# A change to a kernel

A Trainium2 kernel in raw Bass. Each change is traced through the code before it is run; then its result is given, and at the end why.

## The inputs

From the reference program:

~~~python
kernel_name = 'mk_cond_resid_d4_seqx_r4_9c0c0f'
~~~

The reference program's inputs, by name, type and shape:

~~~text
x: float32 [32, 64, 512]
itok_B_1_198: int32 [32]
itok_B_0_3: int32 [32]
itok_B_0_6: int32 [32]
itok_Bx257_0_4111: int32 [32, 257]
itok_B_37_3939: int32 [32]
L0_cond_weights: float32 [200, 64, 64]
L1_cond_W_base: float32 [512, 512]
L1_cond_Wt: float32 [512, 512]
L1_cond_A: float32 [4, 16, 512]
L1_cond_B_w: float32 [4, 512, 16]
L1_cond_Wp: float32 [512, 512]
L1_cond_scaling: float32 [4]
L2_cond_W: float32 [512, 512]
L2_cond_A: float32 [8, 16, 512]
L2_cond_Bm: float32 [8, 512, 16]
L2_cond_scalings: float32 [8]
L3_cond_Wq: float32 [512, 512]
L3_cond_Wk: float32 [256, 512]
L3_cond_Wv: float32 [256, 512]
L3_cond_Wo: float32 [512, 512]
L3_cond_q_norm_scale: float32 [64]
L3_cond_k_norm_scale: float32 [64]
L3_cond_k_blocks: float32 [4112, 4, 16, 64]
L3_cond_v_blocks: float32 [4112, 4, 16, 64]
~~~

## The kernel

This version passes the check below. Parts that the changes do not touch are left out, as marked.

~~~python
from contextlib import ExitStack
import numpy as np
import concourse.bass as bass
from concourse import mybir
F32 = mybir.dt.float32
F32R = mybir.dt.float32r
ARENA = 26880
I32 = mybir.dt.int32
U32 = mybir.dt.uint32
ALU = mybir.AluOpType
ACT = mybir.ActivationFunctionType
AX = mybir.AxisListType
NB, T, D, HD = 32, 64, 512, 64
# ... lines 14 to 31 left out
def _columns(table, widths):
    at = 0
    for name, w in widths:
        table[name] = (at, at + w)
        at += w
    return at
NCF = _columns(CF, [("ident", 128), ("band", 320), ("iotac", 256), ("la", 160), ("lb", 160), ("iota16", 16),
                    ("eps", 1), ("inv", 32), ("t", 1), ("e", 1), ("e64", 1), ("m16", 1), ("val", 1), ("m16b", 1), ("valb", 1)])
NCI = _columns(CI, [("cond", 16), ("kvtok", 16), ("idx1", 32), ("idx2", 32), ("kvall", 32), ("kvw", 1),
                    ("c", 1), ("b257", 1)])
# ... lines 42 to 53 stand in the diff
        if G == 1:
            front += [(("io",), 4), (("spA",), 6), (("spB",), 7), (("bw",), 5)]
        for p in range(4 * G, 4 * G + 4):
            front += [(("kv", p), 4 + p % 4)]
            if p == 5:
                front += [(("kill",), 3)]
        if G < NG - 1:
            front += [(("x1", G + 1, fc), fc) for fc in range(4)]
        front += [(("q", p), p % 4 + (4 if G < NG - 1 else 0)) for p in range(4 * G, 4 * G + 4)]
# ... lines 63 to 74 left out
    table, times = {}, [0] * 8
    for key, bank in front:
        table[key] = (bank, times[bank])
        times[bank] += 1
    for banks, uses in (((0, 1), score + [("f", NPAIR - 1)]), ((4, 5, 6, 7), turned), ((2,), outs), ((3,), wide)):
        for i, key in enumerate(uses):
            bank = banks[i % len(banks)]
            table[key] = (bank, times[bank])
# ... lines 83 to 96 stand in the diff
    ctx = ExitStack()
    with ctx:
        S = {name: ctx.enter_context(nc.semaphore("s_" + name)) for name in SEMS}
        def sb(name, shape, dt=F32):
            return ctx.enter_context(nc.sbuf_tensor(name, shape, dt))
        psum = [ctx.enter_context(nc.psum_tensor(f"ps{i}", [128, 512], F32)) for i in range(8)]
        PS = _banks()
        def at_(*key):
            return psum[PS[key][0]]
        def bank(*key):
            return S[f"b{PS[key][0]}"]
        def out_of(*key):
            return S[f"b{PS[key][0]}"], PS[key][1] + 1
        cf = sb("cf", [128, NCF])
        ci = sb("ci", [128, NCI], I32)
        fs = sb("fs", [128, NFS])
        def c(name, p0=0, p1=128):
            a, b = CF[name]
            return cf[p0:p1, a:b]
# ... lines 116 to 118 left out
        def f(name, p0=0, p1=128):
            a, b = FS[name]
            return fs[p0:p1, a:b]
        ident = c("ident")
# ... lines 123 to 125 left out
        cache = nc.sbuf_base
        KVo = sb("KVo", [128, RO, 4, 512])
        at = sb("at", [128, 4, 64])
        bt = sb("bt", [128, 4, 64])
        mk1 = sb("mk1", [128, 32])
        mk2 = sb("mk2", [128, 32])
        w0i = sb("w0i", [128, 16], I32)
        sq = sb("sq", [128, 2, 512])
        yy = sb("yy", [128, 512])
        t1 = sb("t1", [128, 512])
# ... lines 136 to 138 left out
        nt = sb("nt", [128, 2, 512])
        nq = sb("nq", [128, 2, 512])
# ... lines 141 to 143 left out
        io = sb("io", [128, 2, 32], U32)
# ... lines 145 to 155 left out
        d12 = halves("d12", 0, [128, 4, 512])
        x1 = halves("x1", 4096, [128, 4, 512])
        x3 = halves("x3", 8192, [128, 4, 512])
        wkv = halves("wkv", 12288, [128, 4, 512])
        u1 = halves("u1", 16384, [128, 4, 128])
        u12 = halves("u12", 17408, [128, 4, 128])
        v12 = halves("v12", 18432, [128, 512])
        vu = halves("vu", 19456, [128, 128])
        v2 = halves("v2", 19712, [128, 512])
        zs = place("zs", 20736, [128, 512], F32R)
        z2 = halves("z2", 21248, [128, 512])
        v1T = place("v1T", 22272, [128, 4, 128])
        wq = halves("wq", 22784, [128, 4, 512])
        wor = [place("wora", 0, [128, 2, 512]), place("worb", 6656, [128, 2, 512])]
        wo = halves("wo", 1024, [128, 4, 512])
# ... lines 171 to 185 left out
        wt = x3T[:, :, 1024:1536]
        wp = slot(0)
# ... lines 188 to 190 left out
        d2r = slot(2)
        last = slot(3).rearrange("p a n -> p (a n)")
        w0 = last[:, 0:1024].rearrange("p (a b n) -> p a b n", a=2, b=4)
        u2r = last[:, 1024:1536].rearrange("p (k n) -> p k n", k=4)
        v2r = last[:, 1536:2048]
# ... lines 196 to 198 left out
        tmq = slot(2).rearrange("p a n -> p (a n)")
        E = tmp[0:32, 0:672].rearrange("p (i b) -> p i b", b=32)
        r336 = tmp[0:32, 672:1008]
        w336 = tmp[0:32, 1008:1344]
        CA = tmp[:, 1344:1504]
        CB = tmp[0:32, 1504:1664]
        MA = nc.alloc_sbuf_tensor_at("MA", [128, 672], F32R, offset=cache + 4 * 4096)
        MB = nc.alloc_sbuf_tensor_at("MB", [32, 672], F32R, offset=cache + 4 * 4768)
        idx = x3T[:, 3, 512:1024]
        rows = tmp[0:32, 1664:1920]
        win = tmq[0:32, 1344:1664]
        wine = tmq[0:32, 1664:1984]
        small = sb("small", [128, 160])
        ti = sb("ti", [128, 24], I32)
        blk = sb("blk", [32, 21], I32)
        kvf = small[:, 0:1]
        rf = small[:, 1:2]
        oh = small[0:32, 2:18]
        blkf = small[0:32, 18:39]
        bwA = small[:, 39:40]
        bwB = small[0:32, 40:41]
        tA = small[:, 41:57]
        vA = small[:, 57:73]
        gA = small[:, 73:89]
# ... lines 223 to 231 stand in the diff
        QJ = [("q", p, 8 * (p // 4) + p % 4 + 4) for p in PAIRS]
        LATE = (12, 13, 14, 15)
        def late_part(b):
            a, part_ = divmod(b - 2, 4)
            return (LATE[a], part_) if 0 <= a < 4 else (None, 0)
        def pair_out(b):
            p, u = divmod(b - 3, 2)
            return (p, u) if 0 <= p < NPAIR else (None, 0)
        ALL = slice(None)
        def part(t, *ix):
# ... lines 242 to 249 stand in the diff
            def empty(*key):
                b, n = PS[key]
                if n:
                    pe.wait_ge(S[f"b{b}"], n)
                return psum[b]
            def three(ps, w, x, start, stop):
                mm(ps, w[1], x[0], start=start, stop=False)
                mm(ps, w[0], x[1], start=False, stop=False)
                return mm(ps, w[0], x[0], start=False, stop=stop)
            def layer0(G):
                pe.wait_ge(S["x"], 16 * (G + 1))
                pe.wait_ge(S["w0"], G + 1)
                for fc in range(4):
                    ps = empty("x1", G, fc)
                    for p in range(4):
                        ins = mm(ps[:, p * 128:(p + 1) * 128], xs[:, p, fc * 128:(fc + 1) * 128], w0[:, G % 2, p, :],
# ... lines 266 to 287 stand in the diff
                    for i in range(4):
                        ps = empty("d12", i) if j == 0 else at_("d12", i)
# ... lines 290 to 307 stand in the diff
                    ins = mm(ps[:, 0:128], v1T[:, j, :], u2r[:, j, :], start=(j == 0), stop=(j == 3))
                ins.then_inc(S["vu"])
# ... lines 310 to 316 stand in the diff
                ins.then_inc(S["z1"])
                ps = empty("z2", G)
                if G == 0:
                    pe.wait_ge(*out_of("u12"))
                for k in range(4):
                    three(ps[:, :], part(u12, ALL, k, ALL), part(x1, ALL, k, ALL), k == 0, False)
            def ranks_low(G):
                ps = at_("z2", G)
                if G == 0:
                    pe.wait_ge(S["vuc"], 1)
# ... lines 327 to 341 stand in the diff
                if G == 0 and o == 0:
                    pe.wait_ge(S["v12c"], 1)
                mm(ps[:, :], v12[1][:, C], zs[:, :], start=False, stop=False)
                mm(ps[:, :], v12[0][:, C], zs[:, :], start=False, stop=False)
            def second(G, o):
                C = slice(o * 128, o * 128 + 128)
                if o == 0:
                    if G == 0:
                        pe.wait_ge(S["v2c"], 1)
                    pe.wait_ge(S["z2c"], G + 1)
                three(at_("x3", G, o)[:, :], part(v2, ALL, C), part(z2, ALL, ALL), False, True).then_inc(S["x3"])
            def kv(p):
                G = p // 4
                C = slice((p % 4) * 128, (p % 4) * 128 + 128)
# ... lines 356 to 367 left out
                ins.then_inc(S["kv"])
            def q(p):
                C = slice((p % 4) * 128, (p % 4) * 128 + 128)
# ... lines 371 to 374 left out
            def qt(p):
# ... lines 376 to 381 left out
                ins.then_inc(S["qt"])
            def index_old():
# ... lines 384 to 387 left out
                ins.then_inc(S["io"])
            def index_spread():
# ... lines 390 to 396 left out
                mm(ps[0:32, 8:9], E[:, 20, :], ones[:, 0:1], start=True, stop=True).then_inc(S["bw"])
            def index_kill():
                pe.wait_ge(S["cross"], 1)
                ps = empty("kill")
                mm(ps[:, 0:16], CA[:, 0:128], vA, start=True, stop=False)
                mm(ps[:, 0:16], CB[:, 0:128], vB, start=False, stop=True)
                mm(ps[0:32, 16:32], CA[:, 128:160], vA, start=True, stop=False)
                mm(ps[0:32, 16:32], CB[:, 128:160], vB, start=False, stop=True).then_inc(S["kill"])
# ... lines 405 to 416 stand in the diff
                ps = empty("winT")
                for j in range(2):
                    tr(ps[:, j * 32:(j + 1) * 32], wine[:, j * 128:(j + 1) * 128], i32)
                tr(ps[0:64, 64:96], wine[:, 256:320], i32).then_inc(S["winT"])
            pe.wait_ge(S["plain"], 1)
            for w in (512, 512, 256):
                mm(psum[0][:, 0:w], nt[:, 0, 0:128], nt[:, 0, 0:w], start=True, stop=True)
# ... lines 424 to 445 stand in the diff
                if G == 0:
                    pe.wait_ge(S["wkv"], 1)
                if G == 1:
                    index_old()
                    index_spread()
                for p in range(4 * G, 4 * G + 4):
                    kv(p)
# ... lines 453 to 456 left out
                if G == 0:
                    pe.wait_ge(S["wqc"], 1)
# ... lines 459 to 475 left out
            def scores(j):
                b, gp = j // 2, j % 2
                p, h = b // 2, b % 2
                if j % 4 == 0:
                    pe.wait_ge(*out_of("qt", p))
                pe.wait_ge(*out_of("kt", b, gp))
                ps = (empty("s", 2 * j), empty("s", 2 * j + 1))
                C = slice(gp * 256 + h * 128, gp * 256 + h * 128 + 128)
# ... lines 484 to 494 left out
            def values(j):
# ... lines 496 to 503 left out
                for c_, val in enumerate(vals):
                    for g2 in range(2):
                        g = 2 * gp + g2
                        m = 2 * j + (g2 if c_ < 2 else 1)
                        ins = mm(ps[g2 * 64:g2 * 64 + 64, gp * 128:gp * 128 + 128], val[:, g * 64:g * 64 + 64],
                                 PT[:, m % RT, c_ * 128:(c_ + 1) * 128], start=(c_ == 0), stop=(c_ == 2),
                                 skip_group_check=True)
# ... lines 511 to 557 left out
        def _(act):
            copy = nc.scalar.copy
            def x1c(G):
                for fc in range(4):
                    act.wait_ge(S["x1"], 4 * G + fc + 1)
                    copy(x1[0][:, fc, :], at_("x1", G, fc)[:, :]).then_inc(S["x1h"])
            def square(kind, p, i):
                w = 256 if kind == "k" else 512
                act.wait_ge(S["kv" if kind == "k" else "q"], p + 1)
                if i >= 2:
                    act.wait_ge(S["ssum"], i - 1)
                nc.scalar.square(sq[:, i % 2, 0:w], at_("kv" if kind == "k" else "q", p)[:, 0:w]).then_inc(S["sq"])
            def aside(p):
                act.wait_ge(S["q"], p + 1)
                copy(qraw[p - LATE[0]][:, :], at_("q", p)[:, :]).then_inc(bank("q", p))
            def root(kind, p, i):
                act.wait_ge(S["ssum"], i + 1)
                r = ss[:, i % 4, 0:4 if kind == "k" else 8]
                nc.scalar.activation(r, r, ACT.Sqrt, bias=c("eps")).then_inc(S["root"])
            def new_v(p):
                act.wait_ge(S["turned"], p + 1)
                if p >= 2:
                    act.wait_ge(S[f"n{p % 2}"], 16 * (p // 2))
                copy(nt[:, p % 2, 256:512], at_("kv", p)[:, 256:512]).then_inc(bank("kv", p))
# ... lines 582 to 592 stand in the diff
            act.wait_ge(S["wqr"], 16)
            for k in range(4):
                copy(wq[0][:, k, :], wqr[:, k, :]).then_inc(S["wqh"])
            act.wait_ge(S["ang"], 1)
            nc.scalar.activation(sc[:, 0, :], sq[:, 0, :], ACT.Sin)
            nc.scalar.activation(sc[:, 1, :], yy[:, :], ACT.Sin).then_inc(S["sincos"])
            act.wait_ge(S["sincos"], 1)
            def split_wo(i):
                act.wait_ge(S[f"wor{i}"], 16)
                copy(wo[0][:, 2 * i, :], wor[i][:, 0, :])
                copy(wo[0][:, 2 * i + 1, :], wor[i][:, 1, :]).then_inc(S["woh"])
            for G in range(NG):
                for o in range(4):
                    act.wait_ge(S["x3"], 4 * G + o + 1)
                    copy(x3[0][:, o, :], at_("x3", G, o)[:, :]).then_inc(S["x3h"])
                    copy(x3T[:, o, G * 512:(G + 1) * 512], at_("x3", G, o)[:, :]).then_inc(bank("x3", G, o))
# ... lines 609 to 628 left out
            def qtc(p):
                act.wait_ge(S["qt"], p + 1)
                if p >= RQ:
                    act.wait_ge(S["s"], 8 * (p - RQ) + 8)
                if p == 1:
                    act.wait_ge(S["wo"], 2)
                copy(qT[:, p % RQ, :], at_("qt", p)[:, :]).then_inc(bank("qt", p))
# ... lines 636 to 686 left out
        def _(dve):
            v = nc.vector
            steps = [0]
            def mark(ins):
                steps[0] += 1
                ins.then_inc(S["vstep"])
                return steps[0]
            def step(ins):
                dve.wait_ge(S["vstep"], mark(ins))
# ... lines 696 to 699 left out
            def go(chain, n):
                for _ in range(n):
                    next(chain, None)
            v.memset(nt[:, 0, :], 1.0).then_inc(S["plain"])
            def with_identity(k):
# ... lines 705 to 708 left out
                v.tensor_tensor(o2, o2, ident, ALU.add).then_inc(S["d12i"])
            dve.wait_ge(S["id"], 16)
            with_identity(0)
            dve.wait_ge(S["ci"], 16)
# ... lines 713 to 715 left out
            v.tensor_tensor(w0i[:, :], w0i[:, :], cint("c").to_broadcast([128, 16]), ALU.add).then_inc(S["w0i"])
            v.tensor_tensor(ti[:, 2:3], ti[:, 0:1], cint("b257"), ALU.add).then_inc(S["ti"])
            for k in range(1, 4):
                with_identity(k)
                if k == 1:
                    cleared = mark(v.memset(w0[:, :, :, :], 0.0))
                    v.memset(ones[:, :], 1.0).then_inc(S["ones"])
            dve.wait_ge(S["cf"], 16)
            dve.wait_ge(S["vstep"], cleared)
# ... lines 725 to 729 left out
            def blockdiag(G):
                dve.wait_ge(S[f"stage{G}"], 64)
                if G >= 2:
                    dve.wait_ge(S["x1"], 4 * (G - 2) + 4)
                for h in range(2):
                    a = slice(h * 64, h * 64 + 64)
                    idb = c("ident", h * 64, h * 64 + 64)[:, a]
                    ins = v.tensor_tensor(w0[a, G % 2, :, a], stage(G)[a, :, :],
                                          idb.unsqueeze(1).to_broadcast([64, 4, 64]), ALU.add)
                ins.then_inc(S["w0"])
            def low_half(t, ix, src):
                return v.tensor_tensor(t[1][ix], src, t[0][ix], ALU.subtract)
            def x1l(G):
                for fc in range(4):
                    dve.wait_ge(S["x1h"], 4 * G + fc + 1)
                    low_half(x1, (ALL, fc, ALL), at_("x1", G, fc)[:, :]).then_inc(bank("x1", G, fc))
            def lows(high, t, raw):
                for k in range(4):
                    dve.wait_ge(S[high], k + 1)
                    ins = v.tensor_tensor(t[1][:, k, :], raw[:, k, :], t[0][:, k, :], ALU.subtract)
                return ins
            dve.wait_ge(S["fs"], 16)
            for n, nm in enumerate(("qs", "ks")):
                s2 = f(nm).rearrange("p (a b) -> p a b", a=2)
                v.tensor_scalar(gg[:, 2 * n, :, :], s2, 1.0, 8.0, ALU.add, ALU.mult)
# ... lines 755 to 767 stand in the diff
                    yield from lag(v.tensor_scalar(m_, n_, MAGIC, None, ALU.add))
                    yield from lag(v.tensor_scalar(n_, m_, -MAGIC, None, ALU.add))
                    yield from lag(v.scalar_tensor_tensor(dst, n_, -C1, A, ALU.mult, ALU.add))
                    yield from lag(v.scalar_tensor_tensor(m_, n_, -C2, dst, ALU.mult, ALU.add))
                    yield from lag(v.scalar_tensor_tensor(dst, n_, -C3, m_, ALU.mult, ALU.add))
                    if off:
                        yield from lag(v.tensor_scalar(dst, dst, float(np.pi / 2), None, ALU.add))
                    yield from lag(v.tensor_scalar(dst, dst, 3.1415925, -3.1415925, ALU.min, ALU.max))
# ... lines 776 to 808 stand in the diff
                yield from lag(v.scalar_tensor_tensor(r336.rearrange("p (i o) -> p i o", o=16),
                                                      blkf.unsqueeze(2).to_broadcast([32, 21, 16]), 16.0,
                                                      c("iota16", 0, 32).unsqueeze(1).to_broadcast([32, 21, 16]), ALU.mult, ALU.add))
                v.tensor_tensor(E, blkf.unsqueeze(2).to_broadcast([32, 21, 32]),
                                c("ident", 0, 32)[:, 0:32].unsqueeze(1).to_broadcast([32, 21, 32]), ALU.mult).then_inc(S["E"])
                yield from lag(v.tensor_scalar(rows, r336[:, 0:256], oh[:, 0:1], None, ALU.mult))
                for k in range(1, 16):
                    yield from lag(v.scalar_tensor_tensor(rows, r336[:, k:k + 256], oh[:, k:k + 1], rows, ALU.mult, ALU.add))
# ... lines 817 to 824 left out
            def match():
                dve.wait_ge(S["bw"], 1)
                v.tensor_copy(bwA, at_("bw")[:, 0:1])
                v.tensor_copy(bwB, at_("bw")[0:32, 8:9]).then_inc(bank("bw"))
                dve.wait_ge(*out_of("bw"))
                a, b_ = at_("spA"), at_("spB")
                v.tensor_scalar(MA[:, 0:320], a[:, 0:320], bwA, None, ALU.is_equal)
                v.tensor_scalar(MB[:, 0:320], a[0:32, 0:320], bwB, None, ALU.is_equal).then_inc(bank("spA"))
                v.tensor_scalar(MA[:, 320:672], b_[:, 0:352], bwA, None, ALU.is_equal)
                v.tensor_scalar(MB[:, 320:672], b_[0:32, 0:352], bwB, None, ALU.is_equal).then_inc(S["spread"])
                v.scalar_tensor_tensor(CA, b_[:, 192:352], bwA, c("la"), ALU.is_equal, ALU.mult).then_inc(S["spread"])
                v.scalar_tensor_tensor(CB, b_[0:32, 192:352], bwB, c("lb", 0, 32), ALU.is_equal, ALU.mult).then_inc(bank("spB"))
                dve.wait_ge(*out_of("spB"))
                v.tensor_copy(kvf, rf).then_inc(S["cross"])
            def survive():
                dve.wait_ge(S["kill"], 1)
                ps = at_("kill")
                step(v.tensor_scalar(tA, ps[:, 0:16], 0.0, None, ALU.is_equal))
                v.tensor_scalar(tB, ps[0:32, 16:32], 0.0, None, ALU.is_equal).then_inc(bank("kill"))
# ... lines 844 to 851 stand in the diff
                    w = min(320, 336 - k)
                    yield from lag(v.scalar_tensor_tensor(win[:, 0:w], w336[:, k:k + w], oh[:, k:k + 1], win[:, 0:w], ALU.mult,
                                                          ALU.add))
                yield from lag(v.tensor_scalar(wine, win, 0.0, SKIP, ALU.is_equal, ALU.mult))
                v.scalar_tensor_tensor(wine, win, -1.0, wine, ALU.add, ALU.add).then_inc(S["wine"])
            def indices():
                dve.wait_ge(S["winT"], 1)
                ps = at_("winT")
# ... lines 860 to 862 left out
                v.tensor_copy(inw[64:128, :], pr[:, 1, :]).then_inc(bank("winT"))
            def masked_rank(s, G, mk):
                dve.wait_ge(S[s], G + 1)
                v.tensor_tensor(t1[:, :].rearrange("p (b t) -> p b t", b=8),
                                at_(s, G)[:, :].rearrange("p (b t) -> p b t", b=8),
                                mk[:, 8 * G:8 * G + 8].unsqueeze(2).to_broadcast([128, 8, 64]), ALU.mult).then_inc(bank(s, G))
                dve.wait_ge(*out_of(s, G))
            def z1c(G):
                masked_rank("z1", G, mk1)
                step(v.tensor_copy(zs[:, :], t1[:, :]))
                v.tensor_tensor(zs[64:128, :], t1[64:128, :], zs[64:128, :], ALU.subtract).then_inc(S["z1c"])
            def z2c(G):
                masked_rank("z2", G, mk2)
                step(v.tensor_copy(z2[0][:, :], t1[:, :]))
                v.tensor_tensor(z2[1][:, :], t1[:, :], z2[0][:, :], ALU.subtract).then_inc(S["z2c"])
# ... lines 878 to 886 left out
            def scale(kind, p, i):
# ... lines 888 to 891 left out
                scaled(8, at_("q", p), r).then_inc(bank("q", p))
                dve.wait_ge(*out_of("q", p))
            def late_q(p, i, piece, half):
                C, H = slice(half * 256, half * 256 + 256), slice(half * 4, half * 4 + 4)
# ... lines 896 to 905 left out
                if piece == 1:
                    dve.wait_ge(S["scaled"], 2 * (p - LATE[0]) + 2)
                    dve.wait_ge(S["tr"], i + 1)
                    ins = v.tensor_tensor(o1[:, H, :, :], y[:, H, :, :],
# ... lines 910 to 912 left out
                if piece == 2:
                    ins = v.tensor_tensor(o2[:, :, half, :], y[:, :, 1 - half, :],
# ... lines 915 to 917 left out
                if piece == 3:
                    dve.wait_ge(S["straight"], p + 1)
                    dve.wait_ge(S["crossed"], p + 1)
                    dve.wait_ge(S[f"nq{p % 2}"], 16 * (p // 2))
                    ins = v.tensor_tensor(nq[:, p % 2, C], t1[:, C], t2[:, C], ALU.add)
                    if half:
                        ins.then_inc(S["qr"])
            def rotate_q(kind, p, i):
                dve.wait_ge(S["tr"], i + 1)
                v.tensor_tensor(t1[:, :].rearrange("p (h a d) -> p h a d", a=2, d=32),
                                yy[:, :].rearrange("p (h a d) -> p h a d", a=2, d=32),
                                tr_[:, i % RW, 0, :, :].unsqueeze(1).to_broadcast([128, 8, 2, 32]), ALU.mult).then_inc(S["straight"])
            def add_q(p):
                dve.wait_ge(S["straight"], p + 1)
                dve.wait_ge(S["crossed"], p + 1)
                if p >= 2:
                    dve.wait_ge(S[f"nq{p % 2}"], 16 * (p // 2))
                v.tensor_tensor(nq[:, p % 2, :], t1[:, :], t2[:, :], ALU.add).then_inc(S["qr"])
            def key_job(kind, p, i):
# ... lines 937 to 940 left out
                dve.wait_ge(S["tr"], i + 1)
# ... lines 942 to 951 left out
                step(v.reciprocal(r, r))
                if p >= 2:
                    dve.wait_ge(S[f"n{p % 2}"], 16 * (p // 2))
                v.tensor_tensor(nt[:, p % 2, 0:256].rearrange("p (h d) -> p h d", d=64),
                                yy[:, 0:256].rearrange("p (h d) -> p h d", d=64),
                                r.unsqueeze(2).to_broadcast([128, 4, 64]), ALU.mult).then_inc(S["kr"])
            def lows_wo(i):
# ... lines 959 to 969 stand in the diff
                if G == 0:
                    chain = cache_rows()
                if G == 1:
# ... lines 973 to 980 stand in the diff
                go(chain, 99)
                if G == 1:
                    dve.wait_ge(S["io"], 1)
                    v.tensor_copy(io[:, :, :].rearrange("p a b -> p (a b)"), at_("io")[:, 0:64]).then_inc(bank("io"))
                    match()
                for p in range(4 * G, 4 * G + 4):
                    key_job(*KJ[p])
# ... lines 988 to 1009 left out
            def maskb(b):
                at = 64 * (b % 2)
# ... lines 1012 to 1019 left out
            dve.wait_ge(S["qt"], 1)
            v.tensor_copy(qT[:, 0, :], at_("qt", 0)[:, :]).then_inc(bank("qt", 0))
            reduce(*QJ[LATE[3]])
            dve.wait_ge(S["kt"], 2)
            v.tensor_copy(ks[:, 0, 1, 0:384], at_("kt", 0, 1)[:, 0:384]).then_inc(bank("kt", 0, 1))
# ... lines 1025 to 1090 left out
        def _(pool):
            g = nc.gpsimd
            off = bass.IndirectOffsetOnAxis
            def low_x3(G, o):
                pool.wait_ge(*out_of("x3", G, o))
                g.tensor_tensor(x3[1][:, o, :], x3T[:, o, G * 512:(G + 1) * 512], x3[0][:, o, :], ALU.subtract).then_inc(S["x3l"])
            def crossed(kind, p, i):
# ... lines 1098 to 1100 left out
                pool.wait_ge(S["tr"], i + 1)
                pool.wait_ge(*out_of("q", p))
# ... lines 1103 to 1105 left out
            def turns(kind, p, i):
# ... lines 1107 to 1111 left out
                for a in range(2):
                    ins = g.tensor_tensor(tr_[:, i % RW, a, :, :], sc[:, 1 - a, 32 * p:32 * p + 32].unsqueeze(1).to_broadcast([128, 2, 32]),
                                          gg[:, (0 if kind == "q" else 2) + a, :, :], ALU.mult)
                ins.then_inc(S["tr"])
            def staged(p):
                G = p // 4
                g.indirect_dma_start(stage(G)[:, p % 4, :], None, W0[:, :],
                                     off(ap=w0i[:, p:p + 1].bitcast(U32), axis=0)).then_inc(S[f"stage{G}"], 16)
            pool.wait_ge(S["w0i"], 1)
            for p in range(4):
                staged(p)
# ... lines 1123 to 1129 stand in the diff
                b, i = divmod(n, 4)
                event, count = (("s", 4 * b + 2), ("s", 4 * b + 4), ("kt", 2 * b + 4), ("pt", 4 * b + 4))[i]
                pool.wait_ge(S[event], count)
            def old(p):
                if p >= RO:
                    pool.wait_ge(S["pv"], 4 * (p - RO) + 4)
                for h in range(2):
                    for c_ in range(2):
# ... lines 1138 to 1140 left out
                        g.indirect_dma_start(KVo[:, p % RO, h * 2 + c_, :], None, KV[:, :],
                                             off(ap=io[:, c_, b:b + 1], axis=0)).then_inc(S[f"old{p % RO}{h}{c_}"], 16)
            pool.wait_ge(S["sincos"], 1)
            for G in range(NG):
                if G == 3:
                    pool.wait_ge(S["winT"], 1)
                    pool.wait_ge(S["wqc"], 1)
# ... lines 1148 to 1156 left out
                if G == 1:
                    pool.wait_ge(*out_of("io"))
                    pool.wait_ge(S["wkv"], 1)
                    old(0)
                if G == 2:
                    pool.wait_ge(S["x1"], 16)
                    pool.wait_ge(S["v2c"], 1)
# ... lines 1164 to 1168 left out
            pool.wait_ge(S["kv"], 13)
            g.tensor_copy(mask[:, 0, 256:320], c("band")[:, 256:320])
            g.tensor_copy(mask[:, 1, 0:64], c("band")[:, 256:320]).then_inc(S["mask0"])
            pool.wait_ge(*out_of("winT"))
# ... lines 1173 to 1195 left out
        @block.sync
        def _(sp):
            d = nc.sync.dma_start
            d(d1r[:, 0, :], WB[:, 0, :]).then_inc(S["wb0"], 16)
            d(d2r[:, 0, :], W2[:, 0, :]).then_inc(S["w20"], 16)
            d(ident, CFD[:, 0:128]).then_inc(S["id"], 16)
            d(ci[:, :], CID[:, :]).then_inc(S["ci"], 16)
            for k in range(1, 4):
# ... lines 1204 to 1218 stand in the diff
            for G in range(NG):
                if G + 1 < NG:
                    sp.wait_ge(S["x1"], 4 * G + 4)
                    d(xs, X[:, G + 1, :, :]).then_inc(S["x"], 16)
                if G == 3:
                    sp.wait_ge(S["x3"], 16)
                    d(wor[0][:, :, :], WO[:, 0:2, :]).then_inc(S["wor0"], 16)
                    d(wor[1][:, :, :], WO[:, 2:4, :]).then_inc(S["wor1"], 16)
                    for p in range(2):
                        sp.wait_ge(S[f"nq{p}"], 16)
                        d(ql[:, p, :], SCRQ[p * 128:(p + 1) * 128, :]).then_inc(S[f"ql{p}"], 16)
                for p in range(4 * G, 4 * G + 4):
                    sp.wait_ge(S["kr"], p + 1)
                    sp.wait_ge(*out_of("kv", p))
                    d(SCR[p * 128:(p + 1) * 128, :], nt[:, p % 2, :]).then_inc(S[f"n{p % 2}"], 16)
                for p in range(4 * G, min(4 * G + 4, LATE[0])):
                    sp.wait_ge(S["qr"], p + 1)
                    d(SCRQ[p * 128:(p + 1) * 128, :], nq[:, p % 2, :]).then_inc(S[f"nq{p % 2}"], 16)
            def load_q(p):
                if p >= 2:
                    sp.wait_ge(S["qt"], p - 1)
                sp.wait_ge(S[f"nq{p % 2}"], 16 * (p // 2 + 1))
                d(ql[:, p % 2, :], SCRQ[p * 128:(p + 1) * 128, :]).then_inc(S[f"ql{p % 2}"], 16)
            def new_values(p):
                sp.wait_ge(S[f"new{p % 4}"], 16 * (p // 4 + 1))
                if p >= 4:
                    sp.wait_ge(S["pv"], 4 * (p - 4) + 4)
# ... lines 1246 to 1249 left out
            sp.wait_ge(S["vzero"], 1)
# ... lines 1251 to 1253 left out
            for p in PAIRS:
                sp.wait_ge(*out_of("f", p))
                d(out[p * 128:(p + 1) * 128, :], Fo[:, p % 2, :]).then_inc(S[f"out{p % 2}"], 16)
                if p in (1, 3, 5, 7):
                    late = LATE[p // 2]
                    sp.wait_ge(S["qr"], late + 1)
                    d(SCRQ[late * 128:(late + 1) * 128, :], nq[:, late % 2, :]).then_inc(S[f"nq{late % 2}"], 16)
# ... lines 1261 to 1266 left out
def _constants():
    cf = np.zeros((128, NCF), np.float32)
    ci = np.zeros((128, 2), np.int32)
# ... lines 1270 to 1284 left out
    half = np.float32(10000.0) ** (np.arange(32, dtype=np.float32) / np.float32(32))
# ... lines 1286 to 1296 left out
def _layout(i):
    a = {k: np.asarray(v) for k, v in i.items()}
    cf, cc = _constants()
    cond, i1, i2, kv = (a[k].astype(np.int32) for k in ("itok_B_1_198", "itok_B_0_3", "itok_B_0_6", "itok_B_37_3939"))
    ci = np.zeros((128, NCI), np.int32)
# ... lines 1302 to 1314 left out
    fs = np.zeros((128, NFS), np.float32)
    fs[:, FS["qs"][0]:FS["qs"][1]] = a["L3_cond_q_norm_scale"][None, :]
    fs[:, FS["ks"][0]:FS["ks"][1]] = a["L3_cond_k_norm_scale"][None, :]
    fs[:, FS["s1"][0]] = np.tile(np.repeat(a["L1_cond_scaling"], 16), 2)
# ... lines 1319 to 1322 left out
    at = np.clip(np.arange(257)[:, None] - 16 + np.arange(21)[None, :], 0, 256)
# ... lines 1324 to 1326 left out
    wo = a["L3_cond_Wo"].T.reshape(2, 2, 2, 64, 512).transpose(0, 2, 1, 3, 4).reshape(512, 512)
# ... lines 1328 to 1366 left out
~~~

## The check

Each version is built for the chip and then run in the instruction-level simulator with its race detector on. The run must end, and the outputs must be finite and agree with the reference within bounds. A version can fail by a data race, a semaphore race, a deadlock, NaN or inf, wrong values, a read of memory that it has not written, or a refusal by the build. The simulator fills memory that was never written with NaN and refuses most reads of bytes that still belong to an earlier tile.

## Change 1, to the kernel above

~~~diff
--- before.py
+++ after.py
@@ -42,12 +42,13 @@
 FS = {}
 NFS = _columns(FS, [("qs", 64), ("ks", 64), ("s1", 1), ("s2", 1)])
 def _banks():
-    front = [(("d12", 0), 4), (("u12",), 3), (("d12", 1), 5), (("d12", 2), 6), (("d12", 3), 7)]
-    front += [(("x1", 0, fc), fc) for fc in range(4)] + [(("u1",), 4), (("vt",), 5), (("v12",), 6), (("vu",), 7)]
+    front = [(("d12", 0), 4), (("d12", 1), 5), (("d12", 2), 6), (("d12", 3), 7)]
+    front += [(("x1", 0, fc), fc) for fc in range(4)]
+    front += [(("uv",), 4), (("u12",), 5), (("uvT",), 6), (("v12",), 7), (("vu",), 3)]
     for G in range(NG):
         front += [(("z1", G), 4), (("z2", G), 5)]
         if G == 2:
-            front += [(("win",), 6)]
+            front += [(("win",), 6), (("winB",), 7)]
         if G == 3:
             front += [(("winT",), 6)]
         front += [(("x3", G, o), o) for o in range(4)]
@@ -83,14 +84,14 @@
             times[bank] += 1
     return table
 SEMS = (
-    "x1", "u1", "vt", "d12", "u12", "v12", "vu", "z1", "z2", "x3", "kv", "q", "qt", "io", "bw", "kill", "win", "winT",
+    "x1", "uv", "uvT", "d12", "u12", "v12", "vu", "z1", "z2", "x3", "kv", "q", "qt", "io", "bw", "kill", "win", "winB", "winT",
     "kt", "s", "pt", "pv", "f",
     "x1h", "u1h", "d12h", "u12h", "wkvh", "wqh", "sincos", "sq", "root", "woh", "exp", "oth",
-    "plain", "vstep", "w0i", "ti", "ones", "w0", "d12i", "v12c", "vuc", "wkv", "wqc", "wo", "v2c", "z1c", "z2c",
+    "plain", "vstep", "w0i", "ti", "ones", "w0", "d12i", "v1c", "v12c", "vuc", "wkv", "wqc", "wo", "v2c", "z1c", "z2c",
     "E", "rows", "cross", "alive", "spread", "wine", "inw", "ang", "ssum", "turned", "straight", "scaled", "kr", "qr", "norm",
     "tr", "x3h", "x3l", "crossed", "vzero", "vz0", "vz1", "vz2", "vz3", "mask0",
     "b0", "b1", "b2", "b3", "b4", "b5", "b6", "b7",
-    "ci", "cf", "id", "fs", "x", "stage0", "stage1", "stage2", "stage3", "blk", "wt", "at", "wp", "bt", "u2r", "v2r",
+    "ci", "cf", "id", "fs", "x", "stage0", "stage1", "stage2", "stage3", "blk", "factors", "u2r", "v2r",
     "wb0", "wb1", "wb2", "wb3", "w20", "w21", "w22", "w23", "wqr", "wkr", "wor0", "wor1", "n0", "n1", "nq0", "nq1", "ql0", "ql1", "out0", "out1", "new0", "new1", "new2", "new3",
 ) + tuple(f"{k}{s}{h}{c}" for k in ("old", "patch") for s in range(RO) for h in range(2) for c in range(2))
 def program(nc, X, W0, WB, WT, AT, BT, WP, W2, A2, V2D, WQKV, WO, KV, TBL, CFD, CID, FSD, SCR, SCRQ, out):
@@ -223,9 +224,10 @@
         tB = small[0:32, 89:105]
         vB = small[0:32, 105:121]
         gB = small[0:32, 121:137]
-        VA = sb("VA", [128, 16], F32R)
         ones = sb("ones", [32, 128])
-        VB = sb("VB", [32, 16], F32R)
+        VA = nc.alloc_sbuf_tensor_at("VA", [128, 3, 64], F32R, offset=cache + 4 * (3 * 2048 + 1024))
+        VB = nc.alloc_sbuf_tensor_at("VB", [32, 3, 64], F32R, offset=cache + 4 * (3 * 2048 + 1024 + 192))
+        winS = tmq[0:64, 1664:1888]
         block = ctx.enter_context(nc.Block())
         PAIRS = range(NPAIR)
         KJ = [("k", p, 8 * (p // 4) + p % 4) for p in PAIRS]
@@ -242,8 +244,9 @@
             return tuple(a[ix] for a in t)
         def own(t, odd):
             return t.rearrange("p (g e d) -> p g e d", e=2, d=64)[:, :, odd, :]
-        def twice(key):
-            return at_(key)[:, 0:256].rearrange("p (a n) -> p a n", n=64).unsqueeze(2).to_broadcast([128, 4, 2, 64])
+        def twice(i):
+            return (at_("uvT")[:, :].rearrange("p (a s n) -> p a s n", s=2, n=64)[:, :, i, :].unsqueeze(2)
+                    .to_broadcast([128, 4, 2, 64]))
         @block.tensor
         def _(pe):
             mm, tr = nc.tensor.matmul, nc.tensor.transpose
@@ -266,22 +269,18 @@
                                  start=True, stop=True)
                     ins.then_inc(S["x1"])
             def factors():
-                pe.wait_ge(S["wp"], 16)
-                pe.wait_ge(S["bt"], 16)
-                ps = empty("vt")
+                pe.wait_ge(S["factors"], 64)
+                ps = empty("uv")
+                for j in range(4):
+                    mm(ps[0:64, :], bt[:, j, :], wp[:, j, :], start=(j == 0), stop=(j == 3), skip_group_check=True)
+                    ins = mm(ps[64:128, :], at[:, j, :], wt[:, j, :], start=(j == 0), stop=(j == 3), skip_group_check=True)
+                ins.then_inc(S["uv"])
+            def factors_turned():
+                pe.wait_ge(*out_of("uv"))
+                ps = empty("uvT")
                 for i in range(4):
-                    for j in range(4):
-                        ins = mm(ps[:, i * 64:(i + 1) * 64], wp[:, j, i * 128:(i + 1) * 128], bt[:, j, :],
-                                 start=(j == 0), stop=(j == 3))
-                ins.then_inc(S["vt"])
-                pe.wait_ge(S["wt"], 16)
-                pe.wait_ge(S["at"], 16)
-                ps = empty("u1")
-                for i in range(4):
-                    for j in range(4):
-                        ins = mm(ps[:, i * 64:(i + 1) * 64], wt[:, j, i * 128:(i + 1) * 128], at[:, j, :],
-                                 start=(j == 0), stop=(j == 3))
-                ins.then_inc(S["u1"])
+                    ins = tr(ps[:, i * 128:(i + 1) * 128], nt[:, 1, i * 128:(i + 1) * 128], ident)
+                ins.then_inc(S["uvT"])
             def products():
                 for j in range(4):
                     pe.wait_ge(S["d12i"], j + 1)
@@ -290,18 +289,23 @@
                         ins = mm(ps[:, :], d1r[:, j, i * 128:i * 128 + 128], d2r[:, j, :], start=(j == 0), stop=(j == 3))
                         if j == 3:
                             ins.then_inc(S["d12"])
+            def products_u(half):
                 pe.wait_ge(S["u2r"], 16)
-                ps = empty("u12")
-                for i in range(4):
+                ps = empty("u12") if half == 0 else at_("u12")
+                for i in (2 * half, 2 * half + 1):
                     C = slice(i * 128, i * 128 + 128)
                     for j in range(4):
                         ins = mm(ps[:, C], d1r[:, j, C], u2r[:, j, :], start=(j == 0), stop=(j == 3))
-                ins.then_inc(S["u12"])
+                if half:
+                    ins.then_inc(S["u12"])
             def products_low():
-                pe.wait_ge(*out_of("vt"))
+                pe.wait_ge(S["v1c"], 1)
                 ps = empty("v12")
                 for j in range(4):
-                    ins = mm(ps[:, :], v1T[:, j, :], d2r[:, j, :], start=(j == 0), stop=(j == 3))
+                    for h in range(2):
+                        R = slice(64 * h, 64 * h + 64)
+                        ins = mm(ps[R, 0:256], v1T[:, j, R], d2r[:, j, 256 * h:256 * h + 256], start=(j == 0), stop=(j == 3),
+                                 skip_group_check=True)
                 ins.then_inc(S["v12"])
                 ps = empty("vu")
                 for j in range(4):
@@ -310,7 +314,7 @@
             def ranks(G):
                 ps = empty("z1", G)
                 if G == 0:
-                    pe.wait_ge(*out_of("u1"))
+                    pe.wait_ge(*out_of("uvT"))
                 for k in range(4):
                     pe.wait_ge(*out_of("x1", G, k))
                     ins = three(ps[:, :], part(u1, ALL, k, ALL), part(x1, ALL, k, ALL), k == 0, k == 3)
@@ -327,15 +331,13 @@
                 pe.wait_ge(S["z1c"], G + 1)
                 mm(ps[:, :], vu[1][:, :], zs[:, :], start=False, stop=False)
                 mm(ps[:, :], vu[0][:, :], zs[:, :], start=False, stop=True).then_inc(S["z2"])
-            def dense(G, o, beside=()):
+            def dense(G, o):
                 C = slice(o * 128, o * 128 + 128)
                 if G == 0 and o == 0:
                     pe.wait_ge(*out_of("d12", 3))
                 ps = empty("x3", G, o)
                 for k in range(4):
                     three(ps[:, :], part(d12, ALL, k, C), part(x1, ALL, k, ALL), k == 0, False)
-                    next(beside, None)
-                    next(beside, None)
             def first(G, o):
                 C = slice(o * 128, o * 128 + 128)
                 ps = at_("x3", G, o)
@@ -405,12 +407,17 @@
             def index_win():
                 pe.wait_ge(S["alive"], 1)
                 ps = empty("win")
-                for i in range(21):
-                    mm(ps[0:32, i * 16:(i + 1) * 16], MA[:, i * 32:(i + 1) * 32], VA[:, :], start=True, stop=False)
-                    ins = mm(ps[0:32, i * 16:(i + 1) * 16], MB[:, i * 32:(i + 1) * 32], VB[:, :], start=False, stop=True)
-                    if i == 20:
-                        ins.then_inc(S["win"])
-                    yield
+                for t in range(3):
+                    C = slice(t * 224, t * 224 + 224)
+                    mm(ps[0:64, 0:224], VA[:, t, :], MA[:, C], start=(t == 0), stop=False)
+                    ins = mm(ps[0:64, 0:224], VB[:, t, :], MB[:, C], start=False, stop=(t == 2))
+                ins.then_inc(S["win"])
+            def index_win_turned():
+                pe.wait_ge(*out_of("win"))
+                ps = empty("winB")
+                for i in range(7):
+                    ins = tr(ps[0:32, i * 64:(i + 1) * 64], winS[:, i * 32:(i + 1) * 32], c("ident", 0, 64)[:, 0:64])
+                ins.then_inc(S["winB"])
             def index_winT():
                 pe.wait_ge(S["wine"], 1)
                 i32 = c("ident", 0, 32)[:, 0:32]
@@ -424,22 +431,28 @@
             products()
             layer0(0)
             factors()
+            products_u(0)
+            factors_turned()
+            products_u(1)
             products_low()
             for G in range(NG):
                 ranks(G)
-                beside = iter(index_win() if G == 2 else ())
+                if G == 2:
+                    index_win()
                 if G == 3:
                     index_winT()
-                dense(G, 0, beside)
-                dense(G, 1, beside)
+                dense(G, 0)
+                dense(G, 1)
                 ranks_low(G)
                 first(G, 0)
                 first(G, 1)
-                dense(G, 2, beside)
+                dense(G, 2)
                 first(G, 2)
                 second(G, 0)
                 second(G, 1)
-                dense(G, 3, beside)
+                dense(G, 3)
+                if G == 2:
+                    index_win_turned()
                 first(G, 3)
                 second(G, 2)
                 second(G, 3)
@@ -582,11 +595,13 @@
             for i in range(4):
                 act.wait_ge(S["d12"], i + 1)
                 copy(d12[0][:, i, :], at_("d12", i)[:, :]).then_inc(S["d12h"])
+            x1c(0)
+            act.wait_ge(S["uv"], 1)
+            copy(nt[:, 1, :], at_("uv")[:, :]).then_inc(bank("uv"))
+            act.wait_ge(S["v1c"], 1)
+            copy(u1[0][:, :, :].rearrange("p a (b n) -> p a b n", b=2), twice(1)).then_inc(S["u1h"])
             act.wait_ge(S["u12"], 1)
             copy(u12[0][:, :, :].rearrange("p a b -> p (a b)"), at_("u12")[:, :]).then_inc(S["u12h"])
-            x1c(0)
-            act.wait_ge(S["u1"], 1)
-            copy(u1[0][:, :, :].rearrange("p a (b n) -> p a b n", b=2), twice("u1")).then_inc(S["u1h"])
             act.wait_ge(S["wkr"], 16)
             for k in range(4):
                 copy(wkv[0][:, k, :], wkr[:, k, :]).then_inc(S["wkvh"])
@@ -755,13 +770,13 @@
                 v.tensor_scalar(gg[:, 2 * n + 1, 0, :], s2[:, 1, :], 1.0, -8.0, ALU.add, ALU.mult)
                 mark(v.tensor_scalar(gg[:, 2 * n + 1, 1, :], s2[:, 0, :], 1.0, 8.0, ALU.add, ALU.mult))
             def angles():
-                ang = t1[:, :].rearrange("p (a d) -> p a d", a=16)
+                ang = nt[:, 0, :].rearrange("p (a d) -> p a d", a=16)
                 kvg = t2[:, 0:16]
                 yield from lag(v.tensor_copy(kvg, cint("kvtok")))
                 yield from lag(v.tensor_scalar(kvg, kvg, c("t"), None, ALU.add))
                 yield from lag(v.tensor_tensor(ang, kvg.unsqueeze(2).to_broadcast([128, 16, 32]),
                                                c("inv").unsqueeze(1).to_broadcast([128, 16, 32]), ALU.mult))
-                A = t1[:, :]
+                A = nt[:, 0, :]
                 n_, m_ = idx[:, :], t2[:, :]
                 for dst, off in ((sq[:, 0, :], 0.0), (yy[:, :], 0.25)):
                     yield from lag(v.tensor_scalar(n_, A, float(1.0 / TWO_PI), off, ALU.mult, ALU.add))
@@ -776,33 +791,42 @@
                 v.tensor_copy(nmx[:, 0:1], dst[:, 0:1]).then_inc(S["ang"])
                 dve.wait_ge(S["ang"], 1)
             chain = angles()
-            go(chain, 4)
             blockdiag(0)
             go(chain, 4)
             for i in range(4):
                 dve.wait_ge(S["d12h"], i + 1)
                 low_half(d12, (ALL, i, ALL), at_("d12", i)[:, :]).then_inc(bank("d12", i))
+            x1l(0)
+            dve.wait_ge(S["uvT"], 1)
+            v.tensor_copy(v1T[:, :, :].rearrange("p a (b n) -> p a b n", b=2), twice(0)).then_inc(S["v1c"])
+            dve.wait_ge(S["u1h"], 1)
+            u = [t[:, :, :].rearrange("p a (b n) -> p a b n", b=2) for t in u1]
+            v.tensor_tensor(u[1], twice(1), u[0], ALU.subtract).then_inc(bank("uvT"))
             dve.wait_ge(S["u12h"], 1)
             v.tensor_tensor(u12[1][:, :, :].rearrange("p a b -> p (a b)"), at_("u12")[:, :],
                             u12[0][:, :, :].rearrange("p a b -> p (a b)"), ALU.subtract).then_inc(bank("u12"))
-            x1l(0)
-            dve.wait_ge(S["vt"], 1)
-            v.tensor_copy(v1T[:, :, :].rearrange("p a (b n) -> p a b n", b=2), twice("vt")).then_inc(bank("vt"))
-            dve.wait_ge(S["u1h"], 1)
-            u = [t[:, :, :].rearrange("p a (b n) -> p a b n", b=2) for t in u1]
-            v.tensor_tensor(u[1], twice("u1"), u[0], ALU.subtract).then_inc(bank("u1"))
-            go(chain, 99)
-            dve.wait_ge(S["v2r"], 16)
-            step(v.tensor_scalar(v2r, v2r, f("s2"), None, ALU.mult))
-            step(v.tensor_copy(v2[0][:, :], v2r))
-            v.tensor_tensor(v2[1][:, :], v2r, v2[0][:, :], ALU.subtract).then_inc(S["v2c"])
-            def scaled_halves(key, cols, t, sem):
-                dve.wait_ge(S[key], 1)
-                v.tensor_scalar(t1[:, 0:cols], at_(key)[:, 0:cols], f("s1"), None, ALU.mult).then_inc(bank(key))
+            def scaled_halves(key, raw, t, sem):
                 dve.wait_ge(*out_of(key))
-                step(v.tensor_copy(t[0][:, :], t1[:, 0:cols]))
-                v.tensor_tensor(t[1][:, :], t1[:, 0:cols], t[0][:, :], ALU.subtract).then_inc(S[sem])
+                step(v.tensor_copy(t[0][:, :], raw))
+                v.tensor_tensor(t[1][:, :], raw, t[0][:, :], ALU.subtract).then_inc(S[sem])
                 dve.wait_ge(S[sem], 1)
+            def scaled_v12():
+                dve.wait_ge(S["v12"], 1)
+                for h in range(2):
+                    for to in range(2):
+                        ins = v.tensor_scalar(yy[64 * to:64 * to + 64, 256 * h:256 * h + 256],
+                                              at_("v12")[64 * h:64 * h + 64, 0:256], f("s1", 64 * h, 64 * h + 64), None, ALU.mult)
+                ins.then_inc(bank("v12"))
+                scaled_halves("v12", yy[:, :], v12, "v12c")
+            def scaled_vu():
+                dve.wait_ge(S["vu"], 1)
+                v.tensor_scalar(yy[:, 0:128], at_("vu")[:, 0:128], f("s1"), None, ALU.mult).then_inc(bank("vu"))
+                scaled_halves("vu", yy[:, 0:128], vu, "vuc")
+            def scaled_v2():
+                dve.wait_ge(S["v2r"], 16)
+                step(v.tensor_scalar(v2r, v2r, f("s2"), None, ALU.mult))
+                step(v.tensor_copy(v2[0][:, :], v2r))
+                v.tensor_tensor(v2[1][:, :], v2r, v2[0][:, :], ALU.subtract).then_inc(S["v2c"])
             def cache_rows():
                 dve.wait_ge(S["blk"], 16)
                 yield from lag(v.tensor_copy(blkf, blk[:, :]))
@@ -844,8 +868,11 @@
                 dve.wait_ge(*out_of("kill"))
                 mark(v.tensor_tensor(tA, tA, vA, ALU.mult))
                 step(v.tensor_tensor(tB, tB, vB, ALU.mult))
-                v.tensor_tensor(VA[:, :], tA, gA, ALU.mult)
-                v.tensor_tensor(VB[:, :], tB, gB, ALU.mult).then_inc(S["alive"])
+                dve.wait_ge(S["vstep"], lists)
+                for t in range(3):
+                    v.tensor_tensor(VA[:, t, 16 * t:16 * t + 16], tA, gA, ALU.mult)
+                    ins = v.tensor_tensor(VB[:, t, 16 * t:16 * t + 16], tB, gB, ALU.mult)
+                ins.then_inc(S["alive"])
             def winners():
                 yield from lag(v.tensor_scalar(win, w336[:, 0:320], oh[:, 0:1], None, ALU.mult))
                 for k in range(1, 16):
@@ -959,11 +986,15 @@
                 dve.wait_ge(S["woh"], i + 1)
                 v.tensor_tensor(wo[1][:, 2 * i, :], wor[i][:, 0, :], wo[0][:, 2 * i, :], ALU.subtract)
                 v.tensor_tensor(wo[1][:, 2 * i + 1, :], wor[i][:, 1, :], wo[0][:, 2 * i + 1, :], ALU.subtract).then_inc(S["wo"])
-            scaled_halves("v12", 512, v12, "v12c")
-            scaled_halves("vu", 128, vu, "vuc")
+            scaled_v12()
+            scaled_vu()
             z1c(0)
+            scaled_v2()
             blockdiag(1)
             z2c(0)
+            go(chain, 99)
+            v.memset(VA[:, :, :].bitcast(F32), 0.0)
+            lists = mark(v.memset(VB[:, :, :].bitcast(F32), 0.0))
             lows("wkvh", wkv, wkr).then_inc(S["wkv"])
             lows("wqh", wq, wqr).then_inc(S["wqc"])
             for G in range(NG):
@@ -973,8 +1004,12 @@
                     chain = writers()
                 if G == 2:
                     dve.wait_ge(S["win"], 1)
-                    v.tensor_copy(w336, at_("win")[0:32, 0:336]).then_inc(bank("win"))
-                    dve.wait_ge(*out_of("win"))
+                    v.tensor_copy(winS, at_("win")[0:64, 0:224]).then_inc(bank("win"))
+                    dve.wait_ge(S["winB"], 1)
+                    v.tensor_copy(w336.rearrange("p (t i o) -> p i t o", t=3, o=16),
+                                  at_("winB")[0:32, 0:448].rearrange("p (i n) -> p i n", n=64)[:, :, 0:48]
+                                  .rearrange("p i (t o) -> p i t o", o=16)).then_inc(bank("winB"))
+                    dve.wait_ge(*out_of("winB"))
                     chain = winners()
                 if G == 3:
                     indices()
@@ -1123,7 +1158,7 @@
             pool.wait_ge(S["ti"], 1)
             g.indirect_dma_start(blk[:, :], None, TBL[:, :],
                                  off(ap=ti[0:32, 2:3].bitcast(U32), axis=0)).then_inc(S["blk"], 16)
-            for p, event in zip(range(4, 8), ("u12", "vt", "u1", "v12")):
+            for p, event in zip(range(4, 8), ("uv", "u12", "v12", "vu")):
                 pool.wait_ge(S[event], 1)
                 staged(p)
             def turn_of(n):
@@ -1204,15 +1239,15 @@
                 d(d1r[:, k, :], WB[:, k, :]).then_inc(S[f"wb{k}"], 16)
                 d(d2r[:, k, :], W2[:, k, :]).then_inc(S[f"w2{k}"], 16)
             d(cf[:, 128:NCF], CFD[:, 128:NCF]).then_inc(S["cf"], 16)
-            d(u2r, A2[:, :, :]).then_inc(S["u2r"], 16)
             d(xs, X[:, 0, :, :]).then_inc(S["x"], 16)
             d(fs[:, :], FSD[:, :]).then_inc(S["fs"], 16)
-            d(wp, WP[:, :, :]).then_inc(S["wp"], 16)
-            d(bt[:, :, :], BT[:, :, :]).then_inc(S["bt"], 16)
-            d(wt, WT[:, :, :]).then_inc(S["wt"], 16)
-            d(at[:, :, :], AT[:, :, :]).then_inc(S["at"], 16)
+            d(wp, WP[:, :, :]).then_inc(S["factors"], 16)
+            d(bt[:, :, :], BT[:, :, :]).then_inc(S["factors"], 16)
+            d(wt, WT[:, :, :]).then_inc(S["factors"], 16)
+            d(at[:, :, :], AT[:, :, :]).then_inc(S["factors"], 16)
+            d(u2r, A2[:, :, :]).then_inc(S["u2r"], 16)
             d(v2r, V2D[:, :]).then_inc(S["v2r"], 16)
-            sp.wait_ge(S["vt"], 1)
+            sp.wait_ge(S["uv"], 1)
             d(wkr, WQKV[:, :, 512:1024]).then_inc(S["wkr"], 16)
             sp.wait_ge(S["vu"], 1)
             d(wqr, WQKV[:, :, 0:512]).then_inc(S["wqr"], 16)
~~~

### Trace

1. The diff in order.
 - `_banks`: `u1`/`vt` become `uv` (bank 4), `u12` (5), `uvT` (6), `v12` (7), `vu` (3); `winB` takes bank 7 at G=2.
 - `SEMS`: adds `uv`, `uvT`, `v1c`, `winB`, `factors`; drops the per-load ones.
 - `VA`/`VB` move into the cache at floats 7168 and 7360; `winS` is tmq[0:64,1664:1888].
 - `twice(i)` reads `uvT`.
 - PE: `factors`, `factors_turned`, `products_u(half)`, split `products_low`, `index_win` and `index_win_turned`.
 - ACT: the `uv` copy goes to nt[:,1,:], then u1 and u12 follow.
 - DVE: `angles` uses nt[:,0,:] instead of `t1`; the scaling helpers, `survive`, the memsets and the `winB` copy change.
 - Pool: new events for `staged(4..7)`.
 - SP: load order changes, one `factors` semaphore, and `wkr` waits on `uv`.

2. Bank counts. Bank 4: d12_0, uv (n=1), z1_0 (n=2). Bank 5: d12_1, u12, z2_0. Bank 6: d12_2, uvT. Bank 7: d12_3, v12. Bank 3: x1_3, vu (n=1), x3_0_3 (n=2). Releases: ACT incs b4 after uv; DVE incs b5, b6, b7 and b3 after u12, uvT, v12 and vu. Each use has one release. `winB` (bank 7) follows q(7) and precedes kv(11), released by its DVE copy. The counts agree.

3. Can the start-up cycle? PE: x1, uv, u12 half 0, uvT, half 1, v12, vu. ACT: d12h, x1h, uv copy, wait `v1c`. DVE: d12 lows, x1 lows, wait `uvT`, write v1T, inc `v1c`, wait `u1h`. uvT needs only ACT's uv copy and b6>=1. v12 needs `v1c` and b7>=1; vu needs b3>=1, given by x1l. No circle.

4. The `factors` semaphore: four loads of 16, one wait at 64. Only all four complete meet it, so partial counts are harmless.

5. uv arithmetic: rows 0-63 are bt^T·wp, rows 64-127 at^T·wt. Their start flags act on different quadrants, so by the Trainium skill's PSUM page neither clears the other's bits. Transposing nt[:,1,128i:128i+128] puts V in columns 128i..+63 and U in the next 64, matching `s=0` and `s=1` of `twice`. ACT reads bank 6 only after `v1c`, and DVE reads it again only after `u1h`, so no bank collision.

6. v12: half h is on rows 64h, columns 0:256, and `scaled_v12` writes it to both 64-row halves of yy at column 256h. Starts 0 and 64 with 64 lanes are each one quadrant boundary. All of v12 is rebuilt. `scaled_halves` waits for its last result before `scaled_vu` rewrites yy.

7. Does VA overwrite live data? Floats 7168..7551 lie in u2r (slot 3, 1024:1536). v2r starts at 1536 within the slot, untouched. The memset follows `z2c(0)`, which waits for z2, behind every PE read of u2r. The later reload of slot 3 is gated by `x1` 16 at pool G=2; layer0(3) is presumably issued after `index_win` on PE, though that call is left out. `lists` closes memset against the diagonal writes.

8. Window: row 16t+o, column 32i+b. The transpose gives column 64i+16t+o, and the copy puts it at (t*7+i)*16+o. Rows 48-63 come from zeroed VA columns. PE waits for winS through b6, and DVE overwrites it as wine only after `winB`. Correct values.

9. Loads: is `wkr` now too early, since `uv` precedes the last reads of d1r? Its place is in left-out lines; `old(0)` waiting for `wkv` before filling slot 0 suggests slot 0, where wp was, and `uv` covers wp. The stage placement for `staged(4)` is also left out; nothing is rested on it.

10. `A = nt[:, 0, :]`: who else touches nt[:,0,:]? DVE runs `v.memset(nt[:, 0, :], 1.0).then_inc(S["plain"])`. PE then runs `pe.wait_ge(S["plain"], 1)` and three `mm(psum[0][:, 0:w], nt[:, 0, 0:128], nt[:, 0, 0:w], ...)` with w = 512, 512, 256. These read nt[:,0,0:512] and carry no increment. Formerly the next writers were key_job(0) and new_v(0), far behind PE results. Now it is the third instruction of `angles`.

11. When is that write issued? DVE runs `blockdiag(0)`, then `go(chain, 4)`. The body of `lag` is left out; at one yield per instruction the four trips are kvg copy, kvg add, the product into `ang` = nt[:,0,:], and the first n_. The first DVE wait that descends from PE is `dve.wait_ge(S["d12h"], i + 1)`, printed after `go(chain, 4)`.

12. Is there an indirect order from the warm-up matmuls to that write? DVE's printed waits before it are `id`, `ci`, `cf`, `vstep`, `fs`, `stage0`. The first two, `cf` and `fs` are SP loads issued with no visible PE wait. `stage0` is a Pool DMA behind `w0i`, a DVE increment. `blockdiag(0)` skips its `x1` wait since G<2. `vstep` is DVE's own. PE's first visible increment is `d12`, which reaches DVE only through `d12h`. The write may thus land while the matmul reads, with nothing on the page ordering them. The architecture page of the Trainium skill says engines run independently and meet only through semaphores. `plain` orders memset before read, not read before write.

13. Would timing hide it? The matmuls start early while DVE waits for DMAs, so values would probably be right, since psum[0] from them is discarded. A detector working from orderings still reports the pair; one working from overlap might not.

14. The rest of A's life: ACT writes nt[:,1,:], the other half. z1c and z2c use t1, no longer the angles' buffer. yy is written by the chain only after scaled_vu. These are closed.

15. Forecast: banks, arithmetic and cache reuse close. The unordered pair is the PE warm-up read of nt[:,0,:] and the DVE write of `ang`, present on every schedule and met early. Doubt remains over the hidden `lag` body and the few hidden DVE lines. The likely result is a data race.

Verdict before the run: it fails with a data race (chance of passing: 35 in 100).

### Result

The version failed with a data race.

~~~text
RaceCondition: Single-core race (core 0)
WRITE(nt) without proper synchronization with prior op READ(nt) which is PE instruction #2, but this WRITE is only synchronized with PE instructions through #0.
Prior Instruction I-102 :  PE Matmult out=[dt.float32@ps0_set:[[512, 128], [1, 512]]] in=[dt.float32@nt_set:[[1024, 128], [1, 512]], dt.float32@nt_set:[[1024, 128], [1, 128]]] start_tensor_calc=True stop_tensor_calc=True tile_size=(128, 128) tile_position=(0, 0) 
Current Instruction I-4530 : DVE TensorTensor wait:S[s_vstep]>=13 out=[dt.float32@nt_set:[[1024, 128], [1, 512]]] in=[dt.float32@t2_set:[[512, 128], [1, 16], [0, 32]], dt.float32@cf_set+1041:[[1080, 128], [0, 16], [1, 32]]] op=AluOpType.mult  update:S[s_vstep]++1
~~~

## Trying a fix

Steps 10 to 12 found this. The message's READ(nt) is PE instruction #2, a warm-up matmul reading `nt[:, 0, 0:w]`; the WRITE is DVE's I-4530, the `ang` product, ordered only past #0. Moving `go(chain, 4)` below the `d12h` waits supplies the order.

~~~diff
--- before.py
+++ after.py
@@ -793,8 +793,8 @@
             chain = angles()
             blockdiag(0)
-            go(chain, 4)
             for i in range(4):
                 dve.wait_ge(S["d12h"], i + 1)
                 low_half(d12, (ALL, i, ALL), at_("d12", i)[:, :]).then_inc(bank("d12", i))
+            go(chain, 4)
             x1l(0)
             dve.wait_ge(S["uvT"], 1)
~~~

PE raises `d12` behind the warm-up matmuls, ACT turns it into `d12h`, and DVE now waits for that before `ang` is written. No count, buffer or semaphore changes, and nothing ahead of `go(chain, 99)` needs the chain's results, so no deadlock should follow. The risk is a second race that the first one hid, in the reused cache or at the left-out places of `wkr` and `stage`. Chance of passing: 77 in 100.

The patched version passed the check.

The message shows a moving operand 512 columns wide, which the first two warm-up matmuls share, so it does not show that its READ is the first of them. The run confirms that the order through `d12h` satisfies the detector and that no second fault shows in the check; it was not on a chip. The patch cures the fault for the check and keeps the reuse of `nt`. It holds the chain's first steps behind all of the products, though only the write of `ang` needs an order, and only behind the warm-up matmuls. An increment on the last warm-up matmul with a DVE wait would ask for less order, but was not run.

## Why change 1 failed

The message gives the rule: a write needs an ordering after earlier reads of its bytes by another engine, even when the product of those reads is thrown away. Before the change the angles lived in `t1`, which the warm-up matmuls do not read. By the code a chip's outputs would not be harmed: the product is not copied out, and `layer0` overwrites all of bank 0 with `start=True`. No chip run was made.

On a chip. Only the checker objects to this; by the code and the pages no harm to the result on a chip follows (not run).

The trace in hindsight. Steps 10 to 12 decided it, and they hold. Step 11 rested on the hidden `lag` body; the message's `vstep` wait and the write itself bear it out.

Step 7 guessed at the place of `layer0(3)`, and step 9 at the `wkr` slot; step 9 left the stages open and rested nothing on them. The patched version keeps all of those lines and passes, so in the simulator none of them is a fault. Step 13's doubt is settled: this checker reports the missing order, whatever the likely timing.

To carry over. When scratch data is moved into another buffer, list that buffer's earlier readers on other engines, including matmuls whose results are thrown away. Check that, for each of those engines, some wait before the new write descends from an increment on the last of its reads or on a later compute instruction of the same engine.
